# A change to a kernel

A Trainium2 kernel in raw Bass. Each change is traced through the code before it is run; then its result is given, and at the end why.

## The inputs

From the reference program:

~~~python
kernel_name = 'mk_gnn_resnorm_d4_gnn_r16_31a1ea'
~~~

The reference program's inputs, by name, type and shape:

~~~text
x: float32 [3125, 64]
src: int32 [103125]
dst: int32 [103125]
edge_attr_16: float32 [103125, 16]
edge_type_16: int32 [103125]
edge_type_4: int32 [103125]
edge_weight1: float32 [103125, 1]
L0_gnn_We: float32 [16, 64]
L0_gnn_be: float32 [64]
L0_gnn_W1: float32 [64, 64]
L0_gnn_b1: float32 [64]
L0_gnn_W2: float32 [64, 64]
L0_gnn_b2: float32 [64]
L1_gnn_We1: float32 [64, 128]
L1_gnn_as_e1: float32 [8, 16]
L1_gnn_ad_e1: float32 [8, 16]
L1_gnn_b_e1: float32 [128]
L1_gnn_bn1_g: float32 [128]
L1_gnn_bn1_b: float32 [128]
L1_gnn_We2: float32 [128, 256]
L1_gnn_as_e2: float32 [8, 32]
L1_gnn_ad_e2: float32 [8, 32]
L1_gnn_b_e2: float32 [32]
L1_gnn_Wd1: float32 [32, 128]
L1_gnn_as_d1: float32 [8, 16]
L1_gnn_ad_d1: float32 [8, 16]
L1_gnn_b_d1: float32 [128]
L1_gnn_bn2_g: float32 [128]
L1_gnn_bn2_b: float32 [128]
L1_gnn_Wd2: float32 [128, 512]
L1_gnn_as_d2: float32 [8, 64]
L1_gnn_ad_d2: float32 [8, 64]
L1_gnn_b_d2: float32 [64]
L2_gnn_W: float32 [4, 64, 64]
L2_gnn_b: float32 [4, 64]
L2_gnn_w_ih: float32 [192, 64]
L2_gnn_w_hh: float32 [192, 64]
L2_gnn_b_ih: float32 [192]
L2_gnn_b_hh: float32 [192]
L3_gnn_weight: float32 [16, 64, 64]
~~~

## The kernel

This version passes the check below. Parts that the changes do not touch are left out, as marked.

~~~python
from contextlib import ExitStack
import concourse.bass as bass
from concourse import mybir
ALU = mybir.AluOpType
ACT = mybir.ActivationFunctionType
AX = mybir.AxisListType.X
F32 = mybir.dt.float32
I32 = mybir.dt.int32
BF16 = mybir.dt.bfloat16
FP16 = mybir.dt.float16
N, E, D = 3125, 103125, 64
NB = 25
NP = NB * 128
# ... lines 14 to 17 left out
NT = 806
NTP = 812
NQ = (NT + 3) // 4
SP, SL = 116, 896
K = 13
KR = 2 * K + 2
NG = NT // K
BIG = 1.0e30
CHP = [(c, min(512, NP - c)) for c in range(0, NP, 512)]
CHUNKS = [(0, 4), (4, 4), (8, 4), (12, 1)]
NC_ = len(CHUNKS)
SW = 128 * NS
KG = 16
GR = [(c, min(KG, NT - c)) for c in range(0, NT, KG)]
NGR = len(GR)
SPL = 4064
PG, FIRST = 2, 6
Q_A, Q_B = 31, 82
ROW_GROUPS = list(range(4, NG, 5))
# ... lines 37 to 42 stand in the diff
        self.sem, self.step, self.sent, self.taken = sem, step, 0, 0
    def one(self):
        self.sent += self.step
        return self.sem, self.step
    def now(self):
        return self.sem, self.sent
    def next(self):
        self.taken += self.step
        return self.sem, self.taken
def build(nc, I, out):
    with ExitStack() as ctx:
        ctx.enter_context(nc.allow_non_contiguous_dma(reason="bias columns"))
# ... lines 55 to 57 left out
        def sig(name):
            return Sig(ctx.enter_context(nc.semaphore(name)))
        def dsig(name):
            return Sig(ctx.enter_context(nc.semaphore(name)), 16)
        def dram(name, shape, dt=F32):
            return nc.dram_tensor(name, shape, dt).ap()
        ps = [ctx.enter_context(nc.psum_tensor(f"ps{i}", [128, 512], F32)) for i in range(8)]
        V, A, T = sig("dve_done"), sig("act_done"), sig("pe_done")
        t2v, t2a, a2v = sig("pe_for_dve"), sig("pe_for_act"), sig("act_for_dve")
        const = sig("pool_consts")
        ident = sb("ident", [128, 128])
        iota = sb("iota", [128, 128])
        ones = sb("ones", [1, 128])
        srcT = sb("srcT_s", [128, NT], I32)
        dstT = sb("dstT_s", [128, NT], I32)
        rel = sb("rel", [128, NT])
        ns = sb("ns", [SP, SL])
        dst0 = sb("dst0", [128, 7], I32)
        start = sb("start", [128, NB], I32)
        xn = sb("xn", [128, NB, D])
# ... lines 78 to 80 left out
        arena = pool[:, NP + 1600:NP + 1600 + 18716]
# ... lines 82 to 87 left out
        idx16 = acc4[:, 1, 1536:1536 + NT].bitcast(I32)
        ew = acc4[:, 1, 1536 + NT:1536 + 2 * NT]
        cst = sb("cst_s", [128, 1676])
        row_nos = [ns[0:1, 520 + 128 * j:648 + 128 * j].bitcast(I32) for j in range(2)]
        nos_in = [dsig("row_numbers0_in"), dsig("row_numbers1_in")]
# ... lines 93 to 95 left out
        endT = sb("endT", [128, NT])
# ... lines 97 to 142 left out
        mark = {}
# ... lines 144 to 182 left out
        def vector_prep():
# ... lines 184 to 194 left out
            v.tensor_tensor(out=ns[:, :], in0=dstS[:, 1:SL + 1], in1=dstS[:, 0:SL], op=ALU.is_equal).then_inc(*V.one())
            v.tensor_tensor(out=ne[:, :], in0=dstS[:, 1:SL + 1], in1=dstS[:, 2:SL + 2], op=ALU.is_equal).then_inc(*V.one())
# ... lines 197 to 201 left out
            for i, (lo, hi) in enumerate(HALVES):
                v.tensor_tensor(out=rel[:, lo:hi], in0=dstT[:, lo:hi], in1=ps[i][:, 0:hi - lo],
                                op=ALU.subtract).then_inc(*V.one())
            v.tensor_reduce(out=cfl[:, 0:1], in_=ns[:, :], axis=AX, op=ALU.min).then_inc(*V.one())
            v.tensor_reduce(out=cfl[:, 1:2], in_=ne[:, :], axis=AX, op=ALU.min).then_inc(*V.one())
            v.wait_ge(*V.now())
            for k in range(2):
                v.tensor_copy(cb[:, 8 * k:8 * k + 8], cfl[:, k:k + 1].to_broadcast([SP, 8])).then_inc(*V.one())
# ... lines 210 to 213 left out
            v.tensor_tensor(out=sf, in0=srcS, in1=dstS[:, 1:SL + 1], op=ALU.is_equal).then_inc(*V.one())
# ... lines 215 to 219 left out
            v.tensor_tensor(out=sa_, in0=sa_, in1=sb_, op=ALU.subtract).then_inc(*V.one())
# ... lines 221 to 240 left out
        def vector_keys():
# ... lines 242 to 252 left out
            v.tensor_scalar(dlow[:, 0:NT], dstT[:, :], 511, None, ALU.bitwise_and).then_inc(*V.one())
# ... lines 254 to 256 left out
            v.tensor_scalar(cidx, srcT[:, :], 7, 2, ALU.logical_shift_right, ALU.logical_shift_left).then_inc(*V.one())
            v.wait_ge(*V.now())
            v.tensor_tensor(out=cidx, in0=cidx, in1=et4, op=ALU.bitwise_or).then_inc(*V.one())
            v.tensor_scalar(ctmp, srcT[:, :], 127, 7, ALU.bitwise_and, ALU.logical_shift_left).then_inc(*V.one())
# ... lines 261 to 277 left out
            v.tensor_scalar(tile_flag[:, :, 0], tile_no, 0.0, None, ALU.is_equal).then_inc(*V.one())
# ... lines 279 to 300 left out
        def vector_tile_counts(name, q, row, which, unit):
            hits = count_hits[name].bitcast(FP16).rearrange("p (j c) -> p j c", c=512)
            v.wait_ge(*V.now())
            for j, k in enumerate(which):
                c = 4 * q + k
                if c < NT:
                    count = v.scalar_tensor_tensor(out=hits[:, j, :], in0=row, scalar=keyT[:, c:c + 1],
                                                   in1=unit.to_broadcast([128, 512]), op0=ALU.is_equal, op1=ALU.mult,
                                                   accum_out=cmul[:, c:c + 1])
# ... lines 310 to 321 left out
        def sync_count_rows_l0(gi):
# ... lines 323 to 327 left out
            if gi % 2 == 0:
# ... lines 329 to 331 left out
                s.dma_start(count_rows["l0"][q % 2], row.partition_broadcast(128)).then_inc(*rows_in[q % 2].one())
                if q < NS2:
                    s.dma_start(cnt4[q][:, 0:2 * HALF * 128].rearrange("p (r c) -> p r c", r=8),
                                zero.unsqueeze(1).to_broadcast([128, 8, 1600])).then_inc(*filled.one())
# ... lines 336 to 341 left out
        def vector_segments(j):
# ... lines 343 to 347 left out
            v.tensor_tensor(out=flags, in0=dseg[b][:, 0:n, 1:129], in1=dseg[b][:, 0:n, 0:128],
                            op=ALU.is_equal).then_inc(*V.one())
# ... lines 350 to 365 left out
        def tensor_prep():
# ... lines 367 to 376 left out
            for back in (False, True):
                t.wait_ge(*mark["ends", back])
                t.transpose(ps[5][0:1, 0:SP], cmp_, ident[0:SP, 0:SP]).then_inc(*t2v.one())
                t.wait_ge(*mark["carried", back])
                t.transpose(ps[6][0:SP, 0:1], cr, ident[0:1, 0:1]).then_inc(*t2v.one())
            t.wait_ge(*mark["ws"])
            for c0, m in ((0, 4), (4, 3)):
                for c in range(c0, c0 + m):
                    mm = t.transpose(ps[c0 // 4][:, SP * (c - c0):SP * (c - c0) + SP],
                                     ws[:, 128 * c:128 * c + 128], ident[0:SP, 0:SP])
                mm.then_inc(*t2v.one())
        def gpsimd_prep():
            g.memset(ident[:, :], 0.0).then_inc(*const.one())
            g.iota(iota[:, :], [[1, 128]], base=0, channel_multiplier=0,
                   allow_small_or_imprecise_dtypes=True).then_inc(*const.one())
            g.wait_ge(*const.now())
            g.affine_select(out=ident[:, :], in_=ident[:, :], compare_op=ALU.not_equal, fill=1.0,
                            base=0, pattern=[[-1, 128]], channel_multiplier=1).then_inc(*const.one())
            g.iota(ctil, [[1, NT]], base=0, channel_multiplier=0).then_inc(*const.one())
            g.iota(tile_no, [[128, 7]], base=0, channel_multiplier=1).then_inc(*const.one())
        def sync_prep():
            s.dma_start(srcT[:, :], I["srcT"][:, :]).then_inc(*srcT_in.one())
# ... lines 399 to 403 left out
            s.dma_start(xn[:, :, :], I["x"].rearrange("(b p) f -> p b f", p=128)).then_inc(*lists.one())
            s.dma_start(xT[0:D, :], I["xT"][:, :]).then_inc(*lists.one())
            s.dma_start(srcS, I["srcS"][:, :]).then_inc(*srcs_in.one())
            s.dma_start(endT[:, :].bitcast(I32), I["dstN"][:, :]).then_inc(*next_in.one())
# ... lines 408 to 416 left out
        def vector_windows(gi):
            s0 = gi * K // 4 * 4
            n = min(16, NT - s0)
# ... lines 420 to 422 left out
            return vals[gi * K - s0:gi * K - s0 + K]
        def vector_add_windows(gi, FA, o, added, banks):
            regs = vector_windows(gi)
            for c, (k0, m) in enumerate(CHUNKS):
                bk = (NC_ * gi + c) % banks
                v.wait_ge(o["mm"].sem, NC_ * gi + c + 1)
                for i in range(m):
                    win = acc[0:FA, bass.ds(regs[k0 + i], 128)]
                    if i:
                        v.wait_ge(*V.now())
                    elif added.sent:
                        v.wait_ge(*added.now())
                    add = v.tensor_tensor(out=win, in0=win, in1=ps[bk][0:FA, 128 * i:128 * i + 128], op=ALU.add)
                    add.then_inc(*(added.one() if i == m - 1 else V.one()))
        def gpsimd_tile_flags():
            g.wait_ge(*flag0.now())
            g.wait_ge(*mark["tile_flags"])
            for j in range(7):
# ... lines 441 to 456 stand in the diff
                        out=gb[b][:, k, :], out_offset=None, in_=table,
                        in_offset=bass.IndirectOffsetOnAxis(ap=idx[:, c:c + 1], axis=0)).then_inc(*arrived[b].one())
        def vector_onehot(gi, oh, o, count):
            b = gi % 2
            if gi >= 2:
                v.wait_ge(o["mm"].sem, NC_ * (gi - 1))
            v.tensor_tensor(out=oh[b], in0=count.unsqueeze(1).to_broadcast([128, K, 128]),
                            in1=rel[:, gi * K:(gi + 1) * K].unsqueeze(2).to_broadcast([128, K, 128]),
                            op=ALU.is_equal).then_inc(*o["oh"].one())
        def tensor_products(gi, msg, oh, FA, o, added, banks):
            b = gi % 2
            for c, (k0, m) in enumerate(CHUNKS):
                u = NC_ * gi + c
                if u >= banks:
                    t.wait_ge(added.sem, u - banks + 1)
                for i in range(m):
                    mm = t.matmul(ps[u % banks][0:FA, 128 * i:128 * i + 128], msg[:, k0 + i, :], oh[b][:, k0 + i, :],
                                  start=True, stop=True)
                mm.then_inc(*o["mm"].one())
        def pass_buffers(F, n):
            gb = [x.rearrange("p (k f) -> p k f", f=F) for x in (
                *(ACC[:, 16000 + K * F * j:16000 + K * F * (j + 1)] for j in range(n)),
                arena[:, 0:K * F], arena[:, K * F:2 * K * F])]
            o0 = 2 * K * F
            oh = [arena[:, o0 + j * K * 128:o0 + (j + 1) * K * 128].rearrange("p (k f) -> p k f", f=128)
                  for j in range(2)]
            return gb, oh
        def pass_signals(name, gb):
            return ({"mm": sig(f"mm_{name}"), "oh": sig(f"oh_{name}"), "msg": sig(f"msg_{name}")},
                    sig(f"added_{name}"), [dsig(f"gathered{j}_{name}") for j in range(len(gb))])
        def vector_layernorm():
            sq = arena[:, 0:NB * D].rearrange("p (b f) -> p b f", f=D)
            mu, var, rs = small[:, 0:NB], small[:, 32:32 + NB], small[:, 64:64 + NB]
            def br(x):
                return x.unsqueeze(2).to_broadcast([128, NB, D])
            v.wait_ge(*V.now())
            v.tensor_reduce(out=mu, in_=xn[:, :, :], axis=AX, op=ALU.add).then_inc(*V.one())
# ... lines 494 to 496 left out
            v.tensor_tensor(out=xn[:, :, :], in0=xn[:, :, :], in1=br(mu), op=ALU.subtract).then_inc(*V.one())
            v.wait_ge(*V.now())
            v.tensor_tensor(out=sq, in0=xn[:, :, :], in1=xn[:, :, :], op=ALU.mult).then_inc(*V.one())
            v.wait_ge(*V.now())
            v.tensor_reduce(out=var, in_=sq, axis=AX, op=ALU.add).then_inc(*V.one())
# ... lines 502 to 507 left out
            v.tensor_tensor(out=xn[:, :, :], in0=xn[:, :, :], in1=br(rs), op=ALU.mult).then_inc(*V.one())
# ... lines 509 to 512 left out
        def vector_to_T():
            for j, b0 in enumerate(range(0, NB, 4)):
                nb = min(4, NB - b0)
                v.wait_ge(*t2v.next())
                v.tensor_copy(xT[0:D, 128 * b0:128 * (b0 + nb)], ps[j % 4][0:D, 0:128 * nb]).then_inc(*V.one())
                mark["toT", j] = V.now()
        def tensor_to_T():
            t.wait_ge(*mark["normed"])
            for j, b0 in enumerate(range(0, NB, 4)):
                nb = min(4, NB - b0)
# ... lines 523 to 527 left out
        def vector_add_transposed():
            for j, b0 in enumerate(range(0, NB, 8)):
                nb = min(8, NB - b0)
# ... lines 531 to 534 left out
        def tensor_add_transposed(src):
            for j, b0 in enumerate(range(0, NB, 8)):
                nb = min(8, NB - b0)
# ... lines 538 to 571 left out
        src_turned, hot_made = sig("l0_src_turned"), sig("l0_node_hot_made")
        rows_mm, rows_made = sig("l0_node_rows_mm"), sig("l0_node_rows_made")
# ... lines 574 to 579 left out
        def vector_node_table(step):
            v.wait_ge(*V.now())
            if step == 0:
                v.tensor_copy(x3[:, :, 0, :], xn[:, :, :]).then_inc(*V.one())
                v.tensor_scalar(src16, srcT[:, :], -1600.0, None, ALU.add).then_inc(*V.one())
                v.tensor_copy(ident16, ident[:, :]).then_inc(*V.one())
                v.scalar_tensor_tensor(out=wl[:, 1260:1388], in0=ident[:, :], scalar=1.0, in1=iota[:, :], op0=ALU.mult,
                                       op1=ALU.mult, accum_out=mid_node).then_inc(*V.one())
                v.wait_ge(*V.now())
                v.tensor_tensor(out=xrest, in0=xn[:, :, :], in1=x3[:, :, 0, :], op=ALU.subtract).then_inc(*V.one())
# ... lines 590 to 595 left out
            else:
                v.tensor_tensor(out=x3[:, :, 2, :], in0=xrest, in1=x3[:, :, 1, :], op=ALU.subtract).then_inc(*V.one())
# ... lines 598 to 600 left out
        def vector_node_hot(u):
            for j in range(PG):
                v.wait_ge(src_turned.sem, u - FIRST + 1)
                if u > FIRST:
                    v.wait_ge(rows_mm.sem, PG * (u - 1 - FIRST) + j + 1)
                else:
                    v.wait_ge(*V.now())
                v.tensor_tensor(out=hotT[j], in0=src_row[:, j, :].unsqueeze(1).to_broadcast([128, NB, 128]), in1=nodes,
                                op=ALU.is_equal).then_inc(*hot_made.one())
        def vector_node_rows(u):
            v.wait_ge(rows_mm.sem, PG * (u - FIRST + 1))
            v.tensor_reduce(out=gb0[u % GB0][:, K - PG:K, :], in_=ps[3][:, 0:384].rearrange("p (t k f) -> p t f k", t=2, k=3),
                            axis=AX, op=ALU.add).then_inc(*rows_made.one())
        def tensor_src_rows(u):
            if u == FIRST:
                t.wait_ge(*mark["src16"])
            else:
                t.wait_ge(hot_made.sem, PG * (u - FIRST))
# ... lines 619 to 621 left out
            mm.then_inc(*src_turned.one())
        def tensor_node_rows(u):
            if u == FIRST:
                t.wait_ge(*mark["x3"])
            else:
                t.wait_ge(rows_made.sem, u - FIRST)
            for j in range(PG):
                t.wait_ge(hot_made.sem, PG * (u - FIRST) + j + 1)
# ... lines 630 to 632 left out
                mm.then_inc(*rows_mm.one())
        def vector_l0():
# ... lines 635 to 640 left out
            v.tensor_copy(count0, iota[:, :]).then_inc(*V.one())
# ... lines 642 to 658 left out
        def scalar_l0():
            a.wait_ge(*mark["l0_ready"])
            for gi in range(NG):
                if gi >= 2:
                    a.wait_ge(o_l0["mm"].sem, NC_ * (gi - 1))
# ... lines 664 to 667 left out
                relu.then_inc(*o_l0["msg"].one())
        def tensor_l0():
            t.wait_ge(*w0.now())
            for gi in range(NG):
# ... lines 672 to 679 left out
                if by_products(gi):
                    t.wait_ge(rows_made.sem, gi - FIRST + 1)
# ... lines 682 to 687 left out
                t.wait_ge(o_l0["oh"].sem, gi + 1)
                t.wait_ge(o_l0["msg"].sem, gi + 1)
                tensor_products(gi, mb[b], oh0, 65, o_l0, added_l0, 3)
        def sync_w0():
# ... lines 692 to 694 left out
            s.dma_start(b1, I["L0_gnn_b1"].unsqueeze(1)).then_inc(*w0.one())
            s.dma_start(b2, I["L0_gnn_b2"].partition_broadcast(128)).then_inc(*w0.one())
# ... lines 697 to 719 left out
        def sync_weights(kin, C, W_in, as_in, ad_in):
            HC = 8 * C
            s.dma_start(wl[0:kin, 0:HC], W_in[:, :]).then_inc(*gat_w.one())
            for o, x in ((512, as_in), (1024, ad_in)):
                s.dma_start(wl[:, o:o + HC], x.rearrange("h c -> (h c)").partition_broadcast(128)).then_inc(*gat_w.one())
        def vector_l0_end():
# ... lines 726 to 729 left out
            v.tensor_tensor(out=cum, in0=cum, in1=deg, op=ALU.subtract).then_inc(*V.one())
# ... lines 731 to 741 left out
            for j, b0 in enumerate(range(0, NB, 8)):
                nb = min(8, NB - b0)
# ... lines 744 to 753 left out
        def tensor_l0_end():
# ... lines 755 to 764 left out
            for j, b0 in enumerate(range(0, NB, 8)):
                nb = min(8, NB - b0)
# ... lines 767 to 778 left out
        def scatter_counts(c0, c1, done=None):
            for i in range(c0, c1):
# ... lines 781 to 783 left out
                if i in (0, 2 * Q_A, 2 * Q_B, NT // 2):
                    g.wait_ge(counts_ready.sem, (0, 2 * Q_A, 2 * Q_B, NT // 2).index(i) + 1)
# ... lines 786 to 837 left out
        def sync_slot_flags(h):
            s.wait_ge(*flagged.now())
            s.dma_start(flags, flag_d[HSL * h:HSL * h + HSL, :].rearrange("s k -> (s k)").unsqueeze(0)).then_inc(*flag_in.one())
        def sync_slot_rows(gi):
            if gi == 0:
                sync_slot_flags(0)
                s.dma_start(quad_dst, I["dstT"][0, :].partition_broadcast(128)).then_inc(*quad_in.one())
# ... lines 845 to 851 left out
            elif gi == 18:
# ... lines 853 to 855 left out
                s.dma_start(first_s, firsts.partition_broadcast(128)).then_inc(*rel_in.one())
# ... lines 857 to 860 left out
        def vector_slot_map(gi):
# ... lines 862 to 875 left out
            elif gi == 24:
                v.wait_ge(rel_in.sem, 32)
                v.tensor_tensor(out=relS[:, 0:NS], in0=relS[:, 0:NS], in1=first_s, op=ALU.subtract).then_inc(*V.one())
# ... lines 879 to 881 left out
        def sync_count_rows(name, p):
# ... lines 883 to 885 left out
            s.dma_start(count_rows[name][p % 2][:, 0:512 * len(q)],
                        key_rows[512 * q[0]:512 * (q[-1] + 1)].partition_broadcast(128)).then_inc(*rows_in[p % 2].one())
# ... lines 888 to 897 left out
        def vector_quad_slots(gi):
            b = gi - 10
            if gi == 8:
                v.wait_ge(*V.now())
                v.scalar_tensor_tensor(out=passed[:, 0:128], in0=ident[:, :], scalar=1.0, in1=iota[:, :], op0=ALU.mult,
                                       op1=ALU.mult, accum_out=pidx).then_inc(*V.one())
# ... lines 904 to 907 left out
            elif 0 <= b < NS2:
                for less, least, sums in ((0, pidx, upto), (1, onec[:, 0:1], upto0)):
                    v.wait_ge(*V.now())
                    v.scalar_tensor_tensor(out=passed[:, 1:], in0=quad_s[:, 1:], scalar=float(less - 128 * b), in1=least.to_broadcast(
                        [128, NQ - 1]), op0=ALU.add, op1=ALU.is_le, accum_out=sums[:, b:b + 1]).then_inc(*V.one())
            elif b == NS2:
                v.wait_ge(*V.now())
                v.scalar_tensor_tensor(out=win2, in0=iota[0:1, 0:NS2], scalar=128.0, in1=upto0[0:1, :], op0=ALU.mult,
                                       op1=ALU.subtract).then_inc(*V.one())
                v.tensor_tensor(out=rel2, in0=upto0, in1=upto, op=ALU.subtract).then_inc(*V.one())
# ... lines 918 to 933 left out
        def gat(name, kin, C, dst, following, bn):
# ... lines 935 to 989 left out
            STAGED, PAIRS = STAGED_OF[name], PAIRS_OF[name]
# ... lines 991 to 1011 left out
            def sync_held_rows(p):
                i, part = p // PAIRS, p % PAIRS
# ... lines 1014 to 1038 left out
            def vector_products_table():
                if name == "a":
                    v.wait_ge(slot_out.sem, 32)
                    parts = [(0, NB, xn[:, :, :])]
                else:
                    v.wait_ge(*t2v.next())
                    parts = [(0, 16, ps[0][:, 0:512].rearrange("p (b f) -> p b f", f=32)),
# ... lines 1046 to 1053 left out
                for b0, n, x in parts:
                    for h in range(HV):
                        v.tensor_tensor(out=half(xrest[:, b0:b0 + n, :], h), in0=half(x, h),
                                        in1=x3[:, b0:b0 + n, h, 0, :], op=ALU.subtract).then_inc(*V.one())
                v.tensor_scalar(src16, srcT[:, :], -1600.0, None, ALU.add).then_inc(*V.one())
                v.tensor_copy(ident16, ident[:, :]).then_inc(*V.one())
                v.scalar_tensor_tensor(out=hotT[0][:, 0, :], in0=ident[:, :], scalar=1.0, in1=iota[:, :], op0=ALU.mult,
                                       op1=ALU.mult, accum_out=mid).then_inc(*V.one())
# ... lines 1062 to 1066 left out
                for h in range(HV):
                    v.tensor_tensor(out=x3[:, :, h, 2, :], in0=half(xrest, h), in1=x3[:, :, h, 1, :],
                                    op=ALU.subtract).then_inc(*V.one())
# ... lines 1070 to 1129 left out
            def vector_table():
                v.wait_ge(*weights)
                v.wait_ge(*V.now())
                for k, vec in ((0, av), (1, dv)):
# ... lines 1134 to 1136 left out
                    v.tensor_reduce(out=wa[:, 8 * k:8 * k + 8], in_=pr.rearrange("p (h c) -> p h c", h=8),
                                    axis=AX, op=ALU.add).then_inc(*V.one())
# ... lines 1139 to 1192 left out
            def gpsimd_table():
# ... lines 1194 to 1196 left out
                for b in range(NB):
# ... lines 1198 to 1203 left out
                    rows = min(128, N + 1 - 128 * b)
# ... lines 1205 to 1207 left out
            RT = 32 if C == 64 else 48
            OHT = 24 if C == 64 else 32
# ... lines 1210 to 1251 left out
            def vector_edge_logits(gi):
# ... lines 1253 to 1270 left out
                v.tensor_tensor(out=e, in0=e, in1=ml[0:r, :], op=ALU.subtract).then_inc(*logit.one())
            def vector_edge_weights(gi):
                b, (c, n) = gi % 2, GR[gi]
                rows = gbr[:, c % RT:c % RT + n, :]
                v.wait_ge(mxT.sem, mx0 + gi + 1)
                wk = wp[:, 0:8 * n].rearrange("p (k h) -> p k h", h=8)
                v.tensor_tensor(out=wk, in0=pC[:, 0:8 * n].rearrange("p (k h) -> p k h", h=8),
                                in1=wsT[:, c:c + n].unsqueeze(2).to_broadcast([128, n, 8]), op=ALU.mult).then_inc(*V.one())
# ... lines 1279 to 1365 left out
            def tensor_turn_scores(gi):
# ... lines 1367 to 1370 left out
                t.transpose(eR[0:8 * n, :], sc[:, b, 0:8 * n], ident[:, :]).then_inc(*eT.one())
            def tensor_turn_back(gi):
# ... lines 1373 to 1377 left out
                t.transpose(pC[:, 0:r], et[0:r, b, :], ident[0:r, 0:r]).then_inc(*mxT.one())
            def tensor_tile(tile):
# ... lines 1380 to 1384 left out
                pl, oh = planes(tile), ohr[:, tile % OHT, :]
# ... lines 1386 to 1410 left out
            def gpsimd_pass():
# ... lines 1412 to 1414 left out
                if layer == 0:
                    g.iota(quad_no, [[1, NQ]], base=0, channel_multiplier=0).then_inc(*quad_nos.one())
                for gi in range(NGR):
                    c0, n = GR[gi]
                    for c in range(c0, c0 + n - by_products(gi)):
# ... lines 1420 to 1423 left out
                        g.indirect_dma_start(
                            out=gbr[:, c % RT, 0:RW], out_offset=None, in_=ht,
                            in_offset=bass.IndirectOffsetOnAxis(ap=srcT[:, c:c + 1], axis=0)).then_inc(*gat_g[gi % 3].one())
# ... lines 1427 to 1490 left out
            def sync_slots():
# ... lines 1492 to 1495 left out
                if dst is not None:
                    s.dma_start(small[0:C, 0:1], dst[1].unsqueeze(1)).then_inc(*gat_b.one())
                else:
                    for j, x in enumerate(bn):
                        s.dma_start(small[:, j:j + 1], x.unsqueeze(1)).then_inc(*bn_in.one())
# ... lines 1501 to 1509 left out
            def vector_wholes():
                v.memset(nsum[:, :], 0.0).then_inc(*V.one())
                v.tensor_scalar(con, neg, 0.0, None, ALU.is_equal).then_inc(*V.one())
                v.tensor_reduce(out=whole[:, 0:1], in_=neg[:, 0:CS], axis=AX, op=ALU.add).then_inc(*V.one())
                v.tensor_reduce(out=whole[:, 1:2], in_=neg[:, 1:CS + 1], axis=AX, op=ALU.add).then_inc(*V.one())
                v.wait_ge(*V.now())
                v.tensor_scalar(whole[:, 2:4], whole[:, 0:2], 0.0, None, ALU.is_equal).then_inc(*V.one())
# ... lines 1517 to 1539 left out
            def vector_slots():
# ... lines 1541 to 1552 left out
                v.tensor_tensor(out=xm, in0=xm, in1=fl, op=ALU.subtract).then_inc(*V.one())
# ... lines 1554 to 1560 left out
                v.tensor_tensor(out=fl, in0=fl, in1=xw, op=ALU.subtract).then_inc(*V.one())
# ... lines 1562 to 1571 left out
            def tensor_slots():
# ... lines 1573 to 1577 left out
                for k in range(2):
                    t.wait_ge(*mark["ends", k])
                    t.transpose(ps[5][0:1, 0:128], fl[:, CS - 1:CS], ident[:, :])
                    t.transpose(ps[5][0:1, 128:256], fr[:, 0:1], ident[:, :]).then_inc(*ends_mm.one())
                    t.wait_ge(carried.sem, cr0 + k + 1)
                    t.transpose(ps[6][:, 0:1], crow[:, 0, 0:128], ident[0:1, 0:1])
                    t.transpose(ps[6][:, 1:2], crow[:, 1, 1:129], ident[0:1, 0:1]).then_inc(*carry_mm.one())
            def blocks(j):
                return range(4 * j, min(4 * j + 4, NS)) if 0 <= j < len(CHS) else ()
            def vector_merge():
                v.wait_ge(*V.now())
                for j in range(len(CHS) + 1):
# ... lines 1590 to 1596 left out
                    for b in blocks(j - 1):
                        if b >= 2:
                            v.wait_ge(slot_mm.sem, smm0 + b - 1)
                        v.tensor_tensor(out=shot[b % 2], in0=iota[:, :], in1=relS[:, b:b + 1].to_broadcast([128, 128]),
                                        op=ALU.is_equal).then_inc(*slot_hot.one())
# ... lines 1602 to 1675 left out
        def batchnorm():
            p = small[:, 0:8]
            part = small[:, 16:41]
            x = nsum[:, 0:N]
            o = xT[:, 0:N]
            def vector_bn():
# ... lines 1682 to 1687 left out
                v.tensor_reduce(out=p[:, 3:4], in_=part, axis=AX, op=ALU.add).then_inc(*V.one())
# ... lines 1689 to 1691 left out
                v.tensor_scalar(x, x, p[:, 3:4], None, ALU.subtract).then_inc(*V.one())
# ... lines 1693 to 1698 left out
                v.tensor_reduce(out=p[:, 4:5], in_=part, axis=AX, op=ALU.add).then_inc(*V.one())
# ... lines 1700 to 1726 left out
        def sync_l2_weights():
            s.wait_ge(*mark["wnn"])
            s.dma_start(wc[0:D, :], I["L2_W"][:, :]).then_inc(*w2.one())
            s.dma_start(wc[D:D + 1, :], I["L2_gnn_b"].rearrange("t e -> (t e)").unsqueeze(0)).then_inc(*w2.one())
# ... lines 1731 to 1736 left out
            for p0 in (0, D):
                s.dma_start(w3[p0:p0 + D, :], I["L3_W"][:, :]).then_inc(*w3_in.one())
# ... lines 1739 to 1755 left out
        both = acc4[:, 0, :]
# ... lines 1757 to 1759 left out
        table = arena[:, 0:9600].bitcast(BF16).rearrange("p (b t k f) -> p b t k f", t=4, k=3, f=D)
# ... lines 1761 to 1824 left out
        def vector_gate_h(stp, i):
# ... lines 1826 to 1828 left out
            v.tensor_tensor(out=h, in0=h, in1=n, op=ALU.subtract).then_inc(*V.one())
# ... lines 1830 to 1859 left out
        def table_stage(tb, width, per):
            base = [x.sent for x in tb4]
# ... lines 1862 to 1865 left out
            for b in range(0, NB, 2):
                tensor_blocks(b)
            for b in range(NB):
                sync_block(b, tb, width, per)
        def vector_step_pass(o, added, oh):
            v.wait_ge(*V.now())
            for x in tb4:
                v.wait_ge(*x.now())
            v.memset(acc[0:D, :], 0.0).then_inc(*V.one())
            count = ps[7][:, 0:128]
            v.tensor_copy(count, iota[:, :]).then_inc(*V.one())
            v.wait_ge(*V.now())
# ... lines 1878 to 1885 stand in the diff
        row_tile = [ACC[:, 11600 + 64 * i:11664 + 64 * i] for i in range(NROW)]
        act_row_in = [dsig("act_row_tiles0_in"), dsig("act_row_tiles1_in")]
# ... lines 1888 to 1894 stand in the diff
            v.wait_ge(*row_lists.now())
            v.scalar_tensor_tensor(out=row_idx, in0=row_src, scalar=16.0, in1=row_idx, op0=ALU.mult,
                                   op1=ALU.add).then_inc(*V.one())
            mark["row_idx"] = V.now()
        def sync_row_tiles(rows):
            for x in tb4:
                s.wait_ge(*x.now())
            s.wait_ge(*mark["row_idx"])
            for i in range(NSP):
                if i >= 3:
                    s.wait_ge(row_in[i % 3].sem, 16 * 128 * (i // 3))
                for e0 in range(128 * i, 128 * i + 128, 16):
# ... lines 1907 to 1909 left out
                    for e in range(16):
                        p = e0 - 128 * i + e
                        s.dma_start(row_tile[i][p:p + 1, :],
                                    rows[bass.ds(regs[e], 1), :]).then_inc(*row_in[i % 3].one())
        def scalar_row_tiles(rows, gi):
            i, p0 = gi // 8, 16 * (gi % 8)
            if i < len(ACT_GROUPS):
                e0 = 128 * (NSP + i) + p0
                _, regs = nc.values_load_multi_w_load_instructions(
                    row_idx[0:1, e0:e0 + 16], engines=[mybir.EngineType.Activation], min_val=0, max_val=16 * NP - 1,
                    skip_runtime_bounds_check_because="sources are node numbers, types are 0 to 15")
                for e in range(16):
                    a.dma_start(row_tile[NSP + i][p0 + e:p0 + e + 1, :],
                                rows[bass.ds(regs[e], 1), :]).then_inc(*act_row_in[i % 2].one())
        def scalar_step_pass(o, arrived, gb, rows_d):
            a.wait_ge(*mark["step_ready"])
            a.wait_ge(*mark["row_idx"])
            for x in tb4:
                a.wait_ge(*x.now())
# ... lines 1929 to 1938 stand in the diff
                            a.wait_ge(row_in[i % 3].sem, 16 * 128 * (i // 3 + 1))
                        else:
                            i = ACT_GROUPS.index(gi)
                            a.wait_ge(act_row_in[i % 2].sem, 16 * 128 * (i // 2 + 1))
                            i += NSP
                        if gi >= nb:
                            a.wait_ge(o["mm"].sem, NC_ * (gi - nb + 1))
                        rows = row_tile[i]
                    weigh = a.activation(gb[b][:, k, :], rows, ACT.Copy, scale=ew[:, c:c + 1])
                weigh.then_inc(*o["msg"].one())
# ... lines 1949 to 1957 stand in the diff
            o, added, arrived = pass_signals(name, gb)
            vector_step_pass(o, added, oh)
            rows = tb.rearrange("n (t e) -> (n t) e", e=D)
            scalar_step_pass(o, arrived, gb, rows)
            tensor_step_pass(o, added, oh, gb)
            for x in tb4:
# ... lines 1964 to 1970 stand in the diff
            n = NB * stp + b
            if n >= 2:
                t.wait_ge(row_rest.sem, n - 1)
            if stp and (b % 2 == 0 and b <= 22):
                t.wait_ge(*mark["h", stp - 1, b // 2])
            t.matmul(ps[6 + b % 2][:, 0:256], xT[0:D + 1, 128 * b:128 * b + 128], wc, start=True,
                     stop=True).then_inc(*row_mm.one())
        def scalar_row_high(r0, b):
            a.wait_ge(row_mm.sem, r0 + b + 1)
            a.activation(table[:, b, :, 0, :], ps[6 + b % 2][:, 0:256].rearrange("p (t f) -> p t f", f=D),
                         ACT.Copy).then_inc(*row_high.one())
        def vector_row_rest(r0, b):
# ... lines 1983 to 1985 left out
            v.tensor_tensor(out=rest[b % 2].rearrange("p (t f) -> p t f", f=D),
                            in0=ps[6 + b % 2][:, 0:256].rearrange("p (t f) -> p t f", f=D),
                            in1=table[:, b, :, 0, :], op=ALU.subtract).then_inc(*row_rest.one())
        def scalar_row_mid(r0, b):
            a.wait_ge(row_rest.sem, r0 + b + 1)
            a.activation(table[:, b, :, 1, :], rest[b % 2].rearrange("p (t f) -> p t f", f=D),
                         ACT.Copy).then_inc(*row_mid.one())
        def vector_row_low(r0, b):
            v.wait_ge(row_mid.sem, r0 + b + 1)
            v.tensor_tensor(out=table[:, b, :, 2, :], in0=rest[b % 2].rearrange("p (t f) -> p t f", f=D),
                            in1=table[:, b, :, 1, :], op=ALU.subtract).then_inc(*row_low.one())
        ORDER = [(0, 0), (1, 0), (0, 1), (1, 1)] + [(b, h) for b in range(2, NS2) for h in range(2)]
        PLACE = {x: i for i, x in enumerate(ORDER)}
# ... lines 1999 to 2083 left out
        def vector_hot(stp, b):
# ... lines 2085 to 2087 left out
            v.tensor_tensor(out=hot[b % 2], in0=iota[:, :], in1=rel2[:, b:b + 1].to_broadcast([128, 128]),
                            op=ALU.is_equal).then_inc(*V.one())
        def vector_slot_sum(stp, b):
            v.wait_ge(half_mm.sem, half_of(stp, b, 1) + 1)
            v.tensor_reduce(out=ysum[b % 2], in_=ps[b % 2][:, 0:192].rearrange("p (k f) -> p f k", k=3),
                            axis=AX, op=ALU.add).then_inc(*y_sum.one())
# ... lines 2094 to 2251 left out
        stored = dsig("stored")
        s.wait_ge(*mark["normed"])
        s.dma_start(out[0:24 * 128, :].rearrange("(b p) f -> p b f", p=128), xn[:, 0:24, :]).then_inc(*stored.one())
        s.dma_start(out[24 * 128:N, :], xn[0:N - 24 * 128, 24, :]).then_inc(*stored.one())
        s.wait_ge(*stored.now())
def kernel(**inputs):
# ... lines 2258 to 2262 left out
    arr = {}
    def pad(v, n, fill=0):
        return np.concatenate([v, np.full((n - v.shape[0],) + v.shape[1:], fill, v.dtype)])
    def lay_t(v, fill=0):
        return pad(v, NT * 128, fill).reshape(NT, 128).T
    arr["srcT"] = lay_t(a["src"])
    dpad = np.concatenate([np.full(1, -1, a["dst"].dtype), pad(a["dst"], NGR * KG * 128 + 1, N)])
    rows = np.stack([dpad[t * 128:t * 128 + 130] for t in range(NGR * KG)])
    arr["dstR"] = np.repeat(rows.reshape(NGR, KG, 1, 130), 8, axis=2).reshape(NGR, 8 * KG, 130)
    nxt = rows[:NT, 2:].copy()
    nxt[:, 127] = -1
    arr["dstN"] = nxt.T
    arr["dstL"] = pad(dpad[0::128], 896, N)[:896].reshape(7, 128).T
    arr["dst0"] = pad(dpad[1::128], 896, N)[:896].reshape(7, 128).T
    cst = np.zeros((128, 1676), np.float32)
    for o, q, c, m, n in ((0, 1004, 16, 72, 128), (144, 1260, 32, 100, 32), (444, 1356, 64, 106, 64)):
        f = np.arange(8 * c)
        for r in (0, 32, 64):
            cst[r + f // c, o + 8 + f] = 1
        cst[(8 + f) % m, q + n * ((8 + f) // m) + f % n] = 1
    arr["cst"] = cst
    arr["dstT"] = lay_t(a["dst"], N)
    arr["et4S"] = pad(a["edge_type_4"], SP * SL).reshape(SP, SL)
    arr["et4T"] = lay_t(a["edge_type_4"])
    arr["et16T"] = lay_t(a["edge_type_16"])
# ... lines 2288 to 2293 stand in the diff
    arr["srcS"] = pad(a["src"], SP * SL).reshape(SP, SL)
    arr["x"] = pad(a["x"], NP)
    arr["xT"] = arr["x"].T
    ea = np.concatenate([pad(a["edge_attr_16"], NT * 128), np.ones((NT * 128, 1), np.float32)], axis=1)
    ea = ea.reshape(NG, K, 128, 17).transpose(0, 1, 3, 2)
    ea7, we7 = np.zeros((NG, 128, 256), np.float32), np.zeros((128, 448), np.float32)
    for j in range(7):
        ea7[:, 17 * j:17 * j + 17, 0:128] = ea[:, j]
        if j < 6:
            ea7[:, 17 * j:17 * j + 17, 128:256] = ea[:, 7 + j]
        we7[17 * j:17 * j + 16, 64 * j:64 * j + 64] = a["L0_gnn_We"]
        we7[17 * j + 16, 64 * j:64 * j + 64] = a["L0_gnn_be"]
    arr["ea7"], arr["L0_We7"] = ea7, we7
    for k, v in a.items():
        if k.startswith(("L0", "L1")) or k == "L2_gnn_b":
            arr[k] = v
    arr["L2_W"] = a["L2_gnn_W"].transpose(2, 0, 1).reshape(D, 4 * D)
    arr["L2_wih"] = a["L2_gnn_w_ih"].T
    arr["L2_whh"] = a["L2_gnn_w_hh"].T
    arr["L2_bih"] = a["L2_gnn_b_ih"].reshape(3, D).T
    arr["L2_bhh"] = a["L2_gnn_b_hh"].reshape(3, D).T
    arr["L3_W"] = a["L3_gnn_weight"].transpose(1, 0, 2).reshape(D, 16 * D)
    arr = {"i_" + k: np.ascontiguousarray(v) for k, v in arr.items()}
    aps = {k[2:]: nc.dram_tensor(k, v.shape, mybir.dt.from_np(v.dtype), kind="ExternalInput").ap()
           for k, v in arr.items()}
    out = nc.dram_tensor("o", (N, D), F32, kind="ExternalOutput").ap()
    build(nc, aps, out)
    r = run(nc, [arr], core_ids=[0])
    return r.results[0]["o"]
~~~

## The check

Each version is built for the chip and then run in the instruction-level simulator with its race detector on. The run must end, and the outputs must be finite and agree with the reference within bounds. A version can fail by a data race, a semaphore race, a deadlock, NaN or inf, wrong values, a read of memory that it has not written, or a refusal by the build. The simulator fills memory that was never written with NaN and refuses most reads of bytes that still belong to an earlier tile.

## Change 1, to the kernel above

~~~diff
--- before.py
+++ after.py
@@ -37,6 +37,7 @@
 ACT_GROUPS = [u + 1 if u in ROW_GROUPS else u for u in range(10, NG, 8)]
 PAIRS_OF = {"a": 2, "b": 2, "c": 3, "d": 2}
 STAGED_OF = {q: list(range(2 * PAIRS_OF[q], 50, 2 * PAIRS_OF[q])) for q in "abcd"}
+FIRST3 = 6
 NSP, NROW = len(ROW_GROUPS), len(ROW_GROUPS) + len(ACT_GROUPS)
 class Sig:
     def __init__(self, sem, step=1):
@@ -441,16 +442,16 @@
                 g.indirect_dma_start(
                     out=flag_d, out_offset=bass.IndirectOffsetOnAxis(ap=tile_slot[:, j:j + 1], axis=0),
                     in_=tile_flag[:, j, :], in_offset=None).then_inc(*flagged.one())
-        def gpsimd_gather(table, idx, gb, arrived, read, parts, free=0, ready=None, tiles=lambda gi: K):
+        def gpsimd_gather(table, idx, gb, arrived, read, parts, free=0, ready=None, tiles=lambda gi: K, first=lambda gi: 0):
             nb = len(gb)
             for gi in range(NG):
                 b = gi % nb
                 if ready is not None and gi == free:
                     g.wait_ge(*ready)
                     gpsimd_tile_flags()
-                for k in range(tiles(gi)):
+                for k in range(first(gi), tiles(gi)):
                     c = gi * K + k
-                    part = [i for i, (k0, m) in enumerate(parts) if k0 == k]
+                    part = [i for i, (k0, m) in enumerate(parts) if max(k0, first(gi)) == k]
                     if part and gi >= nb:
                         g.wait_ge(read.sem, len(parts) * (gi - nb) + part[0] + 1)
                     g.indirect_dma_start(
@@ -1878,8 +1879,16 @@
             mark["step_ready"] = V.now()
             for gi in range(NG):
                 vector_onehot(gi, oh, o, count)
+                if gi < 3:
+                    vector_l3_table(gi)
+                if product_l3(gi + 3):
+                    vector_rows_l3(gi + 3)
+                if product_l3(gi + 5):
+                    vector_hot_l3(gi + 5)
                 if gi:
                     vector_add_windows(gi - 1, D, o, added, 6)
+                if product_l3(gi + 2):
+                    vector_types_l3(gi + 2)
             vector_add_windows(NG - 1, D, o, added, 6)
             v.wait_ge(*added.now())
         row_src, row_idx = (ACC[0:1, 6656 + 128 * NROW * j:6656 + 128 * NROW * (j + 1)].bitcast(I32) for j in range(2))
@@ -1888,7 +1897,122 @@
         row_lists, row_in = dsig("row_lists_in"), [dsig(f"row_tiles{j}_in") for j in range(3)]
         def tiles_of(gi):
             return K - 1 if gi in ROW_GROUPS or gi in ACT_GROUPS else K
+        x3_l3 = arena[:, 5000:7400].bitcast(BF16).rearrange("p (b k f) -> p b k f", k=3, f=64)
+        xrest_l3 = arena[:, 7400:9000].rearrange("p (b f) -> p b f", f=64)
+        nodes_l3 = arena[:, 9000:10600].bitcast(FP16).rearrange("p (b e) -> p b e", e=128)
+        src16_l3, ident16_l3 = arena[:, 10600:11003].bitcast(FP16), arena[:, 11010:11074].bitcast(FP16)
+        mid_l3, half_l3, type_l3 = arena[:, 11074:11075], arena[:, 11076:11077], arena[:, 11080:11088]
+        w3p = arena[:, 11100:11612].rearrange("p (j o) -> p j o", o=D)
+        hot_l3 = [arena[:, 11700 + 1600 * j:13300 + 1600 * j].bitcast(FP16).rearrange("p (b e) -> p b e", e=128) for j in range(2)]
+        etype = [arena[:, 14900 + 128 * j:15028 + 128 * j].bitcast(I32) for j in range(2)]
+        masked = [arena[:, 15420 + 1024 * j:16444 + 1024 * j].rearrange("p (j e) -> p j e", e=128) for j in range(2)]
+        xr = [arena[:, 17480 + 128 * j:17608 + 128 * j] for j in range(2)]
+        mid_out = arena[:, 17740:17868]
+        src_l3 = [ps[6][:, o:o + 64].bitcast(FP16) for o in (0, 384)]
+        rows_l3 = [ps[6][:, 64:256], ps[7][:, 256:448]]
+        xT_l3, y_l3 = ps[6][:, 256:384], [ps[7][:, 128:192], ps[7][:, 192:256]]
+        st0, hm0_, rm0_, rd0 = (x.sent for x in (src_turned, hot_made, rows_mm, rows_made))
+        xT_turned, types_masked, y_made = sig("l3_xT_turned"), sig("l3_types_masked"), sig("l3_rows_made")
+        etype_in, w3p_in = [dsig("l3_types0_in"), dsig("l3_types1_in")], dsig("w3p_in")
+        def product_l3(u):
+            return FIRST3 <= u < NG
+        def first_gathered_l3(gi):
+            return 1 if product_l3(gi) else 0
+        def sync_w3p():
+            blocks = I["L3_W"].rearrange("f (j r o) -> f j r o", r=2, o=D)
+            for r in range(2):
+                s.dma_start(w3p[D * r:D * r + D, :, :], blocks[:, :, r, :]).then_inc(*w3p_in.one())
+        def vector_l3_table(step):
+            v.wait_ge(*V.now())
+            if step == 0:
+                v.tensor_scalar(src16_l3, srcT[:, :], -1600.0, None, ALU.add).then_inc(*V.one())
+                v.tensor_copy(ident16_l3, ident[:, :]).then_inc(*V.one())
+                mark["l3_src16"] = V.now()
+                v.tensor_copy(x3_l3[:, :, 0, :], xn[:, :, :]).then_inc(*V.one())
+                v.scalar_tensor_tensor(out=mid_out, in0=ident[:, :], scalar=1.0, in1=iota[:, :], op0=ALU.mult,
+                                       op1=ALU.mult, accum_out=mid_l3).then_inc(*V.one())
+                v.wait_ge(*V.now())
+                v.tensor_scalar(half_l3, mid_l3, 64.0, None, ALU.is_ge).then_inc(*V.one())
+                v.tensor_tensor(out=xrest_l3, in0=xn[:, :, :], in1=x3_l3[:, :, 0, :], op=ALU.subtract).then_inc(*V.one())
+                v.wait_ge(*V.now())
+                v.tensor_scalar(mid_l3, mid_l3, -1600.0, None, ALU.add).then_inc(*V.one())
+                v.tensor_scalar(type_l3, iota[:, 0:8], 2.0, half_l3, ALU.mult, ALU.add).then_inc(*V.one())
+            elif step == 1:
+                v.tensor_scalar(nodes_l3, iota[:, 0:NB].unsqueeze(2).to_broadcast([128, NB, 128]), 128.0, mid_l3,
+                                ALU.mult, ALU.add).then_inc(*V.one())
+                v.tensor_copy(x3_l3[:, :, 1, :], xrest_l3).then_inc(*V.one())
+            else:
+                v.tensor_tensor(out=x3_l3[:, :, 2, :], in0=xrest_l3, in1=x3_l3[:, :, 1, :], op=ALU.subtract).then_inc(*V.one())
+                mark["l3_x3"] = V.now()
+        def vector_hot_l3(u):
+            n = u - FIRST3
+            if n < 2:
+                v.wait_ge(*V.now())
+            else:
+                v.wait_ge(rows_mm.sem, rm0_ + n - 1)
+            v.wait_ge(src_turned.sem, st0 + n + 1)
+            v.tensor_tensor(out=hot_l3[n % 2], in0=src_l3[n % 2].unsqueeze(1).to_broadcast([128, NB, 128]), in1=nodes_l3,
+                            op=ALU.is_equal).then_inc(*hot_made.one())
+        def vector_rows_l3(u):
+            n = u - FIRST3
+            v.wait_ge(rows_mm.sem, rm0_ + n + 1)
+            if n >= 2:
+                v.wait_ge(xT_turned.sem, n - 1)
+            rows = rows_l3[n % 2].rearrange("p (k f) -> p f k", k=3)
+            v.tensor_reduce(out=xr[n % 2][:, 0:D], in_=rows, axis=AX, op=ALU.add).then_inc(*V.one())
+            v.wait_ge(*V.now())
+            v.tensor_copy(xr[n % 2][:, D:2 * D], xr[n % 2][:, 0:D]).then_inc(*rows_made.one())
+        def vector_types_l3(u):
+            n = u - FIRST3
+            v.wait_ge(xT_turned.sem, n + 1)
+            v.wait_ge(etype_in[n % 2].sem, 16 * (n // 2 + 1))
+            if n >= 2:
+                v.wait_ge(y_made.sem, n - 1)
+            for j in range(8):
+                mask = v.scalar_tensor_tensor(out=masked[n % 2][:, j, :], in0=etype[n % 2], scalar=type_l3[:, j:j + 1],
+                                              in1=xT_l3, op0=ALU.is_equal, op1=ALU.mult)
+            mask.then_inc(*types_masked.one())
+        def scalar_types_l3(u):
+            n = u - FIRST3
+            if n >= 2:
+                a.wait_ge(types_masked.sem, n - 1)
+            a.dma_start(etype[n % 2], I["et16R3"][n, :].partition_broadcast(128)).then_inc(*etype_in[n % 2].one())
+        def tensor_src_l3(u):
+            n, c = u - FIRST3, K * u
+            if n == 0:
+                t.wait_ge(*mark["l3_src16"])
+            elif n >= 2:
+                t.wait_ge(hot_made.sem, hm0_ + n - 1)
+            t.transpose(src_l3[n % 2], src16_l3[:, c:c + 1].to_broadcast([128, 128]), ident16_l3).then_inc(*src_turned.one())
+        def tensor_rows_l3(u):
+            n = u - FIRST3
+            if n == 0:
+                t.wait_ge(*mark["l3_x3"])
+            t.wait_ge(hot_made.sem, hm0_ + n + 1)
+            if n >= 2:
+                t.wait_ge(rows_made.sem, rd0 + n - 1)
+            for b in range(NB):
+                mm = t.matmul(rows_l3[n % 2], hot_l3[n % 2][:, b, :], x3_l3[:, b, :, :].rearrange("p k f -> p (k f)"),
+                              start=(b == 0), stop=(b == NB - 1))
+            mm.then_inc(*rows_mm.one())
+        def tensor_turn_l3(u):
+            n = u - FIRST3
+            t.wait_ge(rows_made.sem, rd0 + n + 1)
+            if n:
+                t.wait_ge(types_masked.sem, n)
+            t.transpose(xT_l3, xr[n % 2], ident[:, :]).then_inc(*xT_turned.one())
+        def tensor_types_l3(u, o):
+            n = u - FIRST3
+            t.wait_ge(types_masked.sem, n + 1)
+            if n == 0:
+                t.wait_ge(*w3p_in.now())
+            if n >= 2:
+                t.wait_ge(o["msg"].sem, u - 1)
+            for j in range(8):
+                mm = t.matmul(y_l3[n % 2], masked[n % 2][:, j, :], w3p[:, j, :], start=(j == 0), stop=(j == 7))
+            mm.then_inc(*y_made.one())
         def sync_row_lists():
+            sync_w3p()
             s.dma_start(row_src, I["srcR"][:, :]).then_inc(*row_lists.one())
             s.dma_start(row_idx, I["et16R"][:, :]).then_inc(*row_lists.one())
         def vector_row_lists():
@@ -1929,10 +2053,16 @@
             nb = len(gb)
             for gi in range(NG):
                 b = gi % nb
-                a.wait_ge(arrived[b].sem, 16 * sum(tiles_of(x) for x in range(b, gi + 1, nb)))
+                if product_l3(gi + 6):
+                    scalar_types_l3(gi + 6)
+                a.wait_ge(arrived[b].sem, 16 * sum(tiles_of(x) - first_gathered_l3(x) for x in range(b, gi + 1, nb)))
                 for k in range(K):
                     c = gi * K + k
                     rows = gb[b][:, k, :]
+                    if k < first_gathered_l3(gi):
+                        a.wait_ge(y_made.sem, gi - FIRST3 + 1)
+                        a.wait_ge(o["mm"].sem, NC_ * (gi - nb) + 1)
+                        rows = y_l3[(gi - FIRST3) % 2]
                     if k >= tiles_of(gi):
                         if gi in ROW_GROUPS:
                             i = ROW_GROUPS.index(gi)
@@ -1949,9 +2079,17 @@
                 scalar_row_tiles(rows_d, gi)
         def tensor_step_pass(o, added, oh, gb):
             for gi in range(NG):
+                if product_l3(gi + 6):
+                    tensor_src_l3(gi + 6)
+                if product_l3(gi + 2):
+                    tensor_turn_l3(gi + 2)
                 t.wait_ge(o["oh"].sem, gi + 1)
                 t.wait_ge(o["msg"].sem, gi + 1)
                 tensor_products(gi, gb[gi % len(gb)], oh, D, o, added, 6)
+                if product_l3(gi + 4):
+                    tensor_rows_l3(gi + 4)
+                if product_l3(gi + 2):
+                    tensor_types_l3(gi + 2, o)
             t.wait_ge(*added.now())
         def edge_pass(name, tb, idx):
             gb, oh = pass_buffers(D, 2)
@@ -1964,7 +2102,7 @@
                 g.wait_ge(*x.now())
             g.wait_ge(*mark["step_ready"])
             sync_row_tiles(rows)
-            gpsimd_gather(rows, idx, gb, arrived, o["mm"], CHUNKS, tiles=tiles_of)
+            gpsimd_gather(rows, idx, gb, arrived, o["mm"], CHUNKS, tiles=tiles_of, first=first_gathered_l3)
         row_mm, row_high, row_rest = sig("row_mm"), sig("row_high"), sig("row_rest")
         row_mid, row_low = sig("row_mid"), sig("row_low")
         def tensor_row(stp, b):
@@ -2288,6 +2426,7 @@
     for name, x in (("srcR", "src"), ("et16R", "edge_type_16")):
         arr[name] = pad(a[x], NT * 128).reshape(NT, 128)[[K * gi + K - 1 for gi in ROW_GROUPS + ACT_GROUPS]].reshape(1, 128 * NROW)
     arr["srcR1"] = pad(a["src"], NT * 128).reshape(NT, 128)[[KG * gi for q in "abcd" for gi in STAGED_OF[q]]]
+    arr["et16R3"] = pad(a["edge_type_16"], NT * 128).reshape(NT, 128)[[K * u for u in range(FIRST3, NG)]]
     arr["ewT"] = lay_t(a["edge_weight1"][:, 0])
     d = np.concatenate([np.full(1, -1, a["dst"].dtype), pad(a["dst"], SP * SL + 1, N)])
     arr["dstS"] = np.stack([d[p * SL:p * SL + SL + 2] for p in range(SP)])
~~~

### Trace

1. Hunks in order.
   - `FIRST3 = 6` is added.
   - `gpsimd_gather` gains `first`, which moves the first gathered column and the part test.
   - `vector_step_pass` gains `vector_l3_table`, `vector_rows_l3`, `vector_hot_l3` and `vector_types_l3`.
   - A block of views: arena columns 5000 to 17868, ps[6] and ps[7]. It adds semaphores `xT_turned`, `types_masked`, `y_made`, `etype_in` and `w3p_in`, base counts for `src_turned`, `hot_made`, `rows_mm` and `rows_made`, and the helper functions.
   - `sync_row_lists` calls `sync_w3p`.
   - `scalar_step_pass` calls `scalar_types_l3(gi + 6)`, lowers the `arrived` count and reads `y_l3` for k = 0.
   - `tensor_step_pass` calls src(gi+6), turn(gi+2), rows(gi+4) and types(gi+2).
   - The gather call passes `first=first_gathered_l3`.
   - The host adds `et16R3`, of shape [56, 128].

2. Gather. For gi = 6, k runs from 1, and `max(k0, first(gi)) == k` makes chunk 0 (k0 = 0) match at k = 1. Chunks 4, 8 and 12 match themselves. The reuse wait for chunk 0 is therefore kept. For gi < 6, nothing changes. The Activation count is `sum(tiles_of(x) - first_gathered_l3(x))`, which equals the number of DMAs issued per buffer. This closes.

3. Arena ranges. `pass_buffers(D, 2)` takes 2·13·64 = 1664 columns for gb and 2·13·128 = 3328 for oh, so it ends at 4992. The new views start at 5000. `hot_l3` covers 11700 to 14900, `etype` 14900 to 15156, `masked` 15420 to 17468, `xr` 17480 to 17736 and `mid_out` 17740 to 17868, against an arena width of 18716. `w3p` ends at 11612. There is no overlap inside the block. Whether another live buffer lies there in left-out lines cannot be told.

4. Vector table. At gi = 0, `src16_l3`, `ident16_l3`, `x3_l3` part 0 and `mid_l3` are made. `half_l3` reads `mid_l3` after `v.wait_ge(*V.now())`, and the next wait precedes the rewrite of `mid_l3`. Step 1 waits again before `nodes_l3`. `mark["l3_src16"]` and `mark["l3_x3"]` are set while `vector_step_pass` is traced, ahead of `tensor_step_pass`. This closes.

5. First trips of the Vector and TensorE chain.
   - TensorE gi = 0 runs src(6) after `l3_src16`. TensorE gi = 1 runs src(7).
   - Vector gi = 1 runs hot(6) on `src_turned` 1. Vector gi = 2 runs hot(7) on `src_turned` 2.
   - TensorE gi = 2 runs src(8), which waits for one `hot_made`. It then waits `o["msg"]` ≥ 3, runs products(2), and only then rows(6).
   - Vector gi = 3 runs rows(6), which needs `rows_mm` rm0_ + 1, so it needs TensorE to pass `o["msg"]` ≥ 3.
   - TensorE gi = 4 runs turn(6). Vector gi = 4 runs types(6) after `vector_add_windows(3)`.
   
   If Activation supplies its `msg` increments freely, does this chain progress? products(2) waits `added` up to 6, and add_windows(0) and (1) give 8 by the end of Vector gi = 2. It does.

6. Does Activation supply them? `scalar_step_pass` starts each trip with
   `if product_l3(gi + 6): scalar_types_l3(gi + 6)`.
   - gi = 0: u = 6, n = 0, no wait; the DMA goes into `etype[0]`.
   - gi = 1: u = 7, n = 1, no wait; the DMA goes into `etype[1]`.
   - gi = 2: u = 8, n = 2, `if n >= 2: a.wait_ge(types_masked.sem, n - 1)`, so it waits for `types_masked` ≥ 1.
   
   This wait stands before the weighing of group 2 and its `weigh.then_inc(*o["msg"].one())`.

7. Who raises `types_masked` to 1? It is a new signal that starts at 0, and its only printed increment is `mask.then_inc(*types_masked.one())` in `vector_types_l3`. The first call is u = 6, at Vector gi = 4 (`product_l3(gi + 2)`). Before it, Vector must pass:
   - gi = 3, rows(6): `rows_mm` + 1, from TensorE gi = 2 after products(2);
   - gi = 4, `vector_add_windows(3)`: `o["mm"]` of products(3);
   - `xT_turned` ≥ 1, from TensorE gi = 4.
   
   TensorE gi = 2 first does `t.wait_ge(o["msg"].sem, gi + 1)`, that is ≥ 3. `o["msg"]` counts Activation groups, and groups 0 and 1 give 2. The third increment comes at the end of Activation gi = 2, behind the wait of step 6.

8. Can the circle be broken by another route? Activation's instructions run in program order; its queue is strict FIFO by the Trainium skill's PSUM page. `o["msg"]` is incremented in the printed lines only by `weigh`. Starting values of `rows_mm` and the like do not matter, since `rm0_` is captured as a base and `types_masked` itself has no base. The cycle is:
   - Activation gi = 2 waits for `types_masked` 1;
   - that waits for Vector gi = 4, which waits at gi = 3 for `rows_mm`;
   - that waits for TensorE gi = 2, which waits for `msg` 3;
   - that waits for Activation gi = 2.
   
   It holds on every schedule. In general the wait at Activation trip gi asks for a Vector result of trip gi + 2.

9. Other places, briefly.
   - Accumulation bits. The groups of `tensor_rows_l3` and `tensor_types_l3` are issued whole, one after another, so a `start` that clears the bank's bits meets no open group in ps[6] or ps[7].
   - `masked` reuse waits `y_made` n−1, and y_l3 reuse waits `o["msg"]` u−1, which covers group u−2. Both bases are right.
   - Operands. `type_l3[:, j:j+1]` is a [P,1] scalar. `in1=xT_l3` is the only PSUM tensor input, which the PSUM page of the Trainium skill permits for VectorE.

10. PSUM banks. `tensor_src_l3(7)` writes ps[6] at TensorE gi = 1 with no wait on hot(6), which reads ps[6] columns 0 to 63 on Vector at gi = 1. Later, `count` in ps[7] columns 0 to 127 is read by onehot while TensorE writes `y_l3` and `rows_l3[1]` in the same bank. Can these overlap? The Trainium skill's PSUM page says two engines on one bank and quadrant collide even at different columns, and no printed semaphore orders the first pair. Overlap depends on timing: src(7) follows products(0), which waits for gathers, and hot(6) follows two Vector table passes. This fault is possible, not certain. The ps[7] pairs lie behind the stop of step 8, because y_l3 and rows(7) need TensorE past gi = 2.

11. Ranking. The circular wait at Activation gi = 2 is certain: the `etype` slot wait sits six groups ahead, while its release comes two Vector trips after the same index. The possible bank overlap in ps[6] is second. The expected failure is that the kernel stops early in the step pass, with Activation, TensorE and Vector each waiting on another.

Verdict before the run: it deadlocks (chance of passing: 2 in 100).

### Result

The version failed with a data race.

~~~text
PsumBankConflict: PSUM bank conflict (core 0): PE WRITE(ps6) and the earlier DVE READ(ps6) both use PSUM bank 6, partitions 0-31, and nothing orders them: the earlier instruction is DVE instruction #7127 and engine PE is only synchronized with DVE instructions through #7117.
Prior Instruction I-166244 : DVE TensorTensor wait:S[l0_src_turned]>=57 out=[dt.float16@pool_set+33000:[[47032, 128], [1, 3200]]] in=[dt.float16@ps6_set:[[1024, 128], [0, 25], [1, 128]], dt.float16@pool_set+27600:[[47032, 128], [1, 3200]]] op=AluOpType.is_equal  update:S[l0_node_hot_made]++1
Current Instruction I-182029 :  PE Matmult out=[dt.float16@ps6_set+768:[[1024, 128], [1, 128]]] in=[dt.float16@pool_set+31620:[[47032, 128], [1, 128]], dt.float16@pool_set+30891:[[47032, 128], [0, 128]]] start_tensor_calc=True stop_tensor_calc=True is_transpose=True tile_size=(128, 128) tile_position=(0, 0)  update:S[l0_src_turned]++1
~~~

## Trying a fix

Step 10 found it: PE's write at ps6+768 is `src_l3[1]` for u=7, while DVE #7127, waiting for 57, is `vector_hot_l3(6)`; PE knows DVE through #7117. Each shared bank needs ordered handoffs, its ps[7] pairs included. Step 8's circular wait needs a nearer prefetch.

~~~diff
--- before.py
+++ after.py
@@ -1874,6 +1874,5 @@
                 v.wait_ge(*x.now())
             v.memset(acc[0:D, :], 0.0).then_inc(*V.one())
-            count = ps[7][:, 0:128]
-            v.tensor_copy(count, iota[:, :]).then_inc(*V.one())
+            count = iota[:, :]
             v.wait_ge(*V.now())
             mark["step_ready"] = V.now()
@@ -1887,8 +1886,8 @@
                     vector_hot_l3(gi + 5)
                 if gi:
-                    vector_add_windows(gi - 1, D, o, added, 6)
+                    vector_add_windows(gi - 1, D, o, added, 4)
                 if product_l3(gi + 2):
                     vector_types_l3(gi + 2)
-            vector_add_windows(NG - 1, D, o, added, 6)
+            vector_add_windows(NG - 1, D, o, added, 4)
             v.wait_ge(*added.now())
         row_src, row_idx = (ACC[0:1, 6656 + 128 * NROW * j:6656 + 128 * NROW * (j + 1)].bitcast(I32) for j in range(2))
@@ -1909,6 +1908,6 @@
         xr = [arena[:, 17480 + 128 * j:17608 + 128 * j] for j in range(2)]
         mid_out = arena[:, 17740:17868]
-        src_l3 = [ps[6][:, o:o + 64].bitcast(FP16) for o in (0, 384)]
-        rows_l3 = [ps[6][:, 64:256], ps[7][:, 256:448]]
+        src_l3 = [ps[4][:, o:o + 64].bitcast(FP16) for o in (0, 384)]
+        rows_l3 = [ps[5][:, 64:256], ps[5][:, 256:448]]
         xT_l3, y_l3 = ps[6][:, 256:384], [ps[7][:, 128:192], ps[7][:, 192:256]]
         st0, hm0_, rm0_, rd0 = (x.sent for x in (src_turned, hot_made, rows_mm, rows_made))
@@ -1982,6 +1981,6 @@
             if n == 0:
                 t.wait_ge(*mark["l3_src16"])
-            elif n >= 2:
-                t.wait_ge(hot_made.sem, hm0_ + n - 1)
+            else:
+                t.wait_ge(hot_made.sem, hm0_ + n)
             t.transpose(src_l3[n % 2], src16_l3[:, c:c + 1].to_broadcast([128, 128]), ident16_l3).then_inc(*src_turned.one())
         def tensor_rows_l3(u):
@@ -1990,6 +1989,6 @@
                 t.wait_ge(*mark["l3_x3"])
             t.wait_ge(hot_made.sem, hm0_ + n + 1)
-            if n >= 2:
-                t.wait_ge(rows_made.sem, rd0 + n - 1)
+            if n:
+                t.wait_ge(rows_made.sem, rd0 + n)
             for b in range(NB):
                 mm = t.matmul(rows_l3[n % 2], hot_l3[n % 2][:, b, :], x3_l3[:, b, :, :].rearrange("p k f -> p (k f)"),
@@ -2007,6 +2006,6 @@
             if n == 0:
                 t.wait_ge(*w3p_in.now())
-            if n >= 2:
-                t.wait_ge(o["msg"].sem, u - 1)
+            if n:
+                t.wait_ge(o["msg"].sem, u)
             for j in range(8):
                 mm = t.matmul(y_l3[n % 2], masked[n % 2][:, j, :], w3p[:, j, :], start=(j == 0), stop=(j == 7))
@@ -2054,6 +2053,6 @@
             for gi in range(NG):
                 b = gi % nb
-                if product_l3(gi + 6):
-                    scalar_types_l3(gi + 6)
+                if product_l3(gi + 3):
+                    scalar_types_l3(gi + 3)
                 a.wait_ge(arrived[b].sem, 16 * sum(tiles_of(x) - first_gathered_l3(x) for x in range(b, gi + 1, nb)))
                 for k in range(K):
@@ -2086,5 +2085,5 @@
                 t.wait_ge(o["oh"].sem, gi + 1)
                 t.wait_ge(o["msg"].sem, gi + 1)
-                tensor_products(gi, gb[gi % len(gb)], oh, D, o, added, 6)
+                tensor_products(gi, gb[gi % len(gb)], oh, D, o, added, 4)
                 if product_l3(gi + 4):
                     tensor_rows_l3(gi + 4)
~~~

Products keep banks 0 to 3; sources, rows, turned rows and results get one bank each, and every new write waits for the previous read. The one-hot comparison reads `iota` from SBUF. The type prefetch three groups ahead waits only for a Vector trip one behind. The tighter waits form no circle when followed trip by trip. The remaining risks are earlier users of ps[4] or the arena in left-out lines, and values never yet reached. Chance of passing: 77 in 100.

The patched version passed the check.

The run passes the patch as a whole, which was not run on a chip. Separate banks and one-trip waits order each handoff between engines, so it cures the fault. It gives up two product banks, the two-trip slack of sources, rows and results, half of the type prefetch distance and the PSUM copy of `iota`. No run tested the prefetch hunk alone. The printed lines show no further place to mend.

## Why change 1 failed

The rule is the message's and the Trainium skill's PSUM page: the unit is the bank and quadrant, so two column slots give no protection. That page measures TensorE writes against VectorE reads there, disjoint columns included, as `PSUM_COLLISION` with wrong data; a chip is harmed whenever the two overlap (not run). Before the change, no printed line of this pass used ps[6], and `mm` and `added` guarded the product banks.

The trace in hindsight. Step 10 named this very pair and its missing semaphore, but called it "possible, not certain" because "Overlap depends on timing". The check runs a race detector, and the message objects that "nothing orders them", so missing order is enough. Step 11 then ranked a stall at trip 2 above an access at trip 1; `tensor_src_l3(7)` opens TensorE trip 1 and needs only `msg` 1 from Activation, so it can run before the stall.

Steps 6 to 8 hold on recount. That deadlock was not run; the patched version lacks it, since `scalar_types_l3(gi + 3)` puts the first such wait at trip 5, for a Vector result of trip 4.

Step 10 also missed src(8): it waits only for `hm0_ + 1`, so nothing orders it after hot(7)'s read of ps[6], and it comes before the `msg` 3 wait (not run). In the printed lines of the patched pass ps[7] holds only `y_l3`, since rows have moved to ps[5] and `count` is `iota`.

To carry over. When a change gives two engines separate columns of one PSUM bank in the same 32-partition quadrant, list the wait for every trip, including the second, where a slot rule of `n >= 2` waits for nothing. Rank an unordered pair by the trip at which it is issued, ahead of any later stall.
